# A change to a kernel

A Trainium2 kernel in raw Bass. Each change is traced through the code before it is run; then its result is given, and at the end why.

## The inputs

From the reference program:

~~~python
kernel_name = 'mk_flamingo_gated_d1_seqx_r4_b375f2'
~~~

The reference program's inputs, by name, type and shape:

~~~text
x: float32 [4, 512, 512]
ctx_1024: float32 [4, 512, 256]
g_xattn: float32 [1]
g_ffn: float32 [1]
L0_xattn_in_proj_w: float32 [512, 256]
L0_xattn_conv_w: float32 [512, 4]
L0_xattn_conv_b: float32 [512]
L0_xattn_x_proj_w: float32 [48, 512]
L0_xattn_dt_proj_w: float32 [512, 16]
L0_xattn_dt_proj_b: float32 [512]
L0_xattn_A_log: float32 [512, 16]
L0_xattn_D: float32 [512]
L0_ffn_W1: float32 [7, 512, 512]
L0_ffn_Wg: float32 [7, 512, 512]
L0_ffn_W2: float32 [7, 512, 512]
L0_ffn_Ws1: float32 [512, 512]
L0_ffn_Wsg: float32 [512, 512]
L0_ffn_Ws2: float32 [512, 512]
L0_ffn_gate_w: float32 [512, 7]
L0_ffn_gate_b: float32 [7]
L0_ffn_biases: float32 [7]
~~~

## The kernel

This version passes the check below. Parts that the changes do not touch are left out, as marked.

~~~python
from contextlib import ExitStack
import concourse.bass as bass
from concourse import mybir
F32 = mybir.dt.float32
F32R = mybir.dt.float32r
ALU = mybir.AluOpType
ACT = mybir.ActivationFunctionType
AX_X = mybir.AxisListType.X
P = 128
NAMES = ["x", "ctxT", "g_xattn", "g_ffn", "in_wT", "conv_w", "conv_b", "xproj_wT", "dt_wT", "dt_b", "A_log", "D",
         "W1", "Wg", "W2", "Ws1", "Wsg", "Ws2", "gate_w", "gate_b", "biases", "ident", "earlier"]
def gated_block(nc, t, out):
    NB, L, DI = t["x"].shape
    DM = t["ctxT"].shape[1]
    NE = t["W1"].shape[0]
    DS = t["A_log"].shape[1]
    DC = t["conv_w"].shape[1]
    DR = t["dt_wT"].shape[0]
    XP = DR + 2 * DS
    TOP_K = 3
    EPS = 1e-5
    T = DI // P
    KM = DM // P
    STEPS = NE + 1
    assert L == DI and t["W1"].shape[1:] == (DI, DI)
    assert DS == 16 and NE == 7 and NB >= 3
    xd_dram = nc.dram_tensor("xd_scratch", (NB, 2 * DS, L), F32, kind="Internal").ap()
    xin_dram = nc.dram_tensor("xin_scratch", (NB, P, T, L), F32, kind="Internal").ap()
    split_dram = nc.dram_tensor("split_scratch", (STEPS, 3, P, T, 2 * DI), F32, kind="Internal").ap()
    with ExitStack() as ctx:
        def sb(name, shape, dt=F32):
            return ctx.enter_context(nc.sbuf_tensor(name, shape, dt))
        def sem(name):
            return ctx.enter_context(nc.semaphore(name))
# ... lines 35 to 60 left out
        z2 = sb("z2", [P, T, L])
# ... lines 62 to 74 left out
        acc = sb("acc", [P, T, DI])
        x_hi = sb("x_hi", [P, T, L], F32R)
        x_lo = sb("x_lo", [P, T, L], F32R)
        h_tmp = [sb(f"h_tmp{i}", [P, L]) for i in range(2)]
        h_hi = sb("h_hi", [P, T, L], F32R)
        h_lo = sb("h_lo", [P, T, L], F32R)
# ... lines 81 to 89 left out
        coef = sb("coef", [P, T, NE])
        next_ctxT = acc[:, 0:KM]
        ps_h1 = [ctx.enter_context(nc.psum_tensor(f"ps_h1{i}", [P, L], F32)) for i in range(2)]
        ps_hg = ctx.enter_context(nc.psum_tensor("ps_hg", [P, L], F32))
        ps_y = [ctx.enter_context(nc.psum_tensor(f"ps_y{i}", [P, L], F32)) for i in range(3)]
        ps_mid = [ctx.enter_context(nc.psum_tensor(f"ps_mid{i}", [P, L], F32)) for i in range(2)]
        conv_ps = [ps_h1[0], ps_h1[1], ps_hg, ps_y[0]]
        first_y = conv_ps
        staged = [acc[:, KM + i, :] for i in range(2)]
        const_ld = sem("const_ld")
# ... lines 100 to 131 left out
        zvar = sem("zvar")
        mv_done = sem("mv_done")
        zrstd = sem("zrstd")
# ... lines 135 to 151 left out
        h1_done = sem("h1_done")
        hg_done = sem("hg_done")
        t_done = sem("t_done")
        m_done = sem("m_done")
        h_made = sem("h_made")
        hh_ready = sem("hh_ready")
        hl_ready = sem("hl_ready")
        y_done = sem("y_done")
        acc_done = sem("acc_done")
        w1h = sem("w1h")
        wgh = sem("wgh")
# ... lines 163 to 168 left out
        RING = len(bc_ld)
# ... lines 170 to 175 left out
        WARM_START, WARM_CONV, WARM_NORM = 9, 17, 29
        NCONST = 14
        def some(count):
            return not (isinstance(count, int) and count <= 0)
        def half(w, j, low):
            part = w_split[w][:, j, low * DI:(low + 1) * DI]
            return part.rearrange("p (k c) -> p k c", k=T) if w < 2 else part
# ... lines 183 to 187 left out
        FRONT = ["xproj", "init0", "dt0", "init1", "dt1", "ccols", "dt2", "init2", "dt3", "init3", "z0", "z1", "z2", "z3"]
        FIRST_FRONT = [name for name in FRONT if not name.startswith("init")]
        MID_FIRST = len(FIRST_FRONT) + T * DS + T
        MID_TURN = len(FRONT) + T * DS + T + 2
# ... lines 192 to 376 left out
        def _(pe):
            def three_passes(out_, lhs, rhs, sides, first, last):
                for q, (a, c) in enumerate(sides):
                    mm = pe.matmul(out_, lhs[a], rhs[c], start=first and q == 0, stop=last and q == len(sides) - 1)
                return mm
            def keep_warm(count, bank):
                for _ in range(count):
                    pe.matmul(bank[:], gw_hi[:, 0, :], gw_hi[:].rearrange("p k e -> p (k e)"),
                              start=True, stop=True).then_inc(warm, 1)
            def in_proj(m, et):
                context = next_ctxT if m % 2 else ctxT
                if m == 0:
                    bank = conv_ps[et]
                else:
                    bank = ps_y[1 + et % 2]
                    if T * (m - 1) + et >= 2:
                        pe.wait_ge(in_staged, T * (m - 1) + et - 1)
                    if et == 0:
# ... lines 395 to 398 left out
                for k in range(KM):
                    mm = pe.matmul(bank[:], in_w[:, k, et * P:(et + 1) * P], context[:, k, :],
                                   start=k == 0, stop=k == KM - 1)
                mm.then_inc(inproj_done, 1)
            def mid_free(bank, before):
                if some(before):
# ... lines 405 to 454 left out
            def router_columns(b):
                bank, before = mid_router(b, 0)
                mid_free(bank, before)
                for k in range(T):
                    mm = three_passes(ps_mid[bank][:], [gw_hi[:, k, :], gw_lo[:, k, :]], [x_hi[:, k, :], x_lo[:, k, :]],
                                      ((0, 0), (0, 1), (1, 0)), k == 0, k == T - 1)
                mm.then_inc(mid_done[bank], 1)
            def router_rows(b):
                bank, before = mid_router(b, 1)
                pe.wait_ge(mid_read[0], mid_router(b, 0)[1] + 1)
                mid_free(bank, before)
                for i in range(T):
                    mm = pe.matmul(ps_mid[bank][:, i * 8:i * 8 + NE], logits_T[:, i * P:(i + 1) * P], ident[0:NE, 0:NE],
                                   start=True, stop=True)
                mm.then_inc(mid_done[bank], 1)
            def weights_ready(w, step, j):
                if isinstance(step, int) and step < STEPS:
                    hi, lo = ((w1h, w1l), (wgh, wgl), (w2h, w2l))[w]
                    pe.wait_ge(hi, T * step + j + 1)
                    pe.wait_ge(lo, T * step + j + 1)
                else:
                    pe.wait_ge(split_ld[w][j], 16 * (step - STEPS + 1))
            def up(step, j):
                weights_ready(0, step, j)
                if j >= 2:
                    pe.wait_ge(m_done, T * step + j - 1)
                product(ps_h1[j % 2], 0, j).then_inc(h1_done, 1)
            def gate(step, j):
                weights_ready(1, step, j)
                if j >= 1:
                    pe.wait_ge(h_made, T * step + j)
                product(ps_hg, 1, j).then_inc(hg_done, 1)
            def product(ps, w, j):
                for k in range(T):
                    mm = three_passes(ps[:], [half(w, j, low)[:, k, :] for low in (0, 1)],
                                      [x_hi[:, k, :], x_lo[:, k, :]], ((0, 0), (0, 1), (1, 0)), k == 0, k == T - 1)
                return mm
            def down_high(step, tiles):
                for j in range(T):
                    pe.wait_ge(hh_ready, T * step + j + 1)
                    weights_ready(2, step, j)
                    for i in tiles:
                        three_passes(ps_y[i % 3][:], [h_hi[:, j, i * P:(i + 1) * P]], [half(2, j, 0), half(2, j, 1)],
                                     ((0, 0), (0, 1)), j == 0, False)
            def down_low(step, tiles):
                for i in tiles:
                    for j in range(T):
                        pe.wait_ge(hl_ready, T * step + j + 1)
                        mm = pe.matmul(ps_y[i % 3][:], h_lo[:, j, i * P:(i + 1) * P], half(2, j, 0),
                                       start=False, stop=j == T - 1)
                    mm.then_inc(y_done, 1)
            def step_(step, between=lambda g: None, before_down=None):
                for j in range(T):
                    up(step, j)
                    between(2 * j)
                    gate(step, j)
                    between(2 * j + 1)
                if some(step):
                    pe.wait_ge(acc_done, T * step)
                down_high(step, (0, 1))
                between(2 * T)
                down_low(step, (0, 1))
                between(2 * T + 1)
                down_high(step, (2,))
                down_low(step, (2,))
                between(2 * T + 2)
                pe.wait_ge(acc_done, T * step + 1)
                down_high(step, (3,))
                down_low(step, (3,))
                between(2 * T + 3)
            def shared_step(b, m=None):
                def between(g):
                    if g == 1:
                        router_columns(b)
                    if g == 3:
                        router_rows(b)
                    if m is not None:
                        front(m, *{5: ("xproj", "init0"), 6: ("dt0", "init1"), 7: ("dt1", "ccols"), 8: ("dt2", "init2"),
                                   9: ("dt3", "init3"), 10: ("z0", "z1")}.get(g, ()))
                pe.wait_ge(*taken(b, column_place(b, T - 1)))
                step_(STEPS * b, between)
            def state_sums(m, first):
                def between(g):
                    n = first + g // T
                    if 0 <= n < DS:
                        state_to_rows(m, n, g % T)
                return between
            def batch(b, m):
                shared_step(b, m)
                step_(STEPS * b + 1, lambda g: front(m, *{4: ("z2",), 5: ("z3",)}.get(g, ())))
                for e in range(2, NE):
                    step_(STEPS * b + e, state_sums(m, 3 * (e - 2)))
                step_(STEPS * b + NE, state_sums(m, DS - 1))
                x2_to_columns(m)
            pe.wait_ge(setup_v, 1)
            keep_warm(WARM_START, ps_h1[0])
# ... lines 551 to 576 left out
            with pe.Fori(1, NB - 1) as b:
                batch(b, b + 1)
            shared_step(NB - 1)
            with pe.Fori(1, STEPS) as e:
                step_(STEPS * (NB - 1) + e)
        @block.scalar
        def _(act):
            small = [
                (conv_w[:], t["conv_w"].rearrange("(t p) c -> p t c", p=P)),
# ... lines 586 to 591 left out
            ]
            def front_conv(m):
                if some(m):
                    act.wait_ge(bmul_done, 2 * DS * m)
                if some(m):
                    act.wait_ge(xin_ld, 16 * m)
                for et in range(T):
                    if not some(m):
                        act.wait_ge(inproj_done, et + 1)
                    act.activation(u[:, et, :], conv_in(m, et), ACT.Identity, bias=conv_b[:, et:et + 1],
                                   scale=conv_w[:, et, DC - 1:DC]).then_inc(tap0_done, 1)
            def front_tanh(m):
                if some(m):
                    act.wait_ge(scan_done, 2 * DS * m)
                for et in range(T):
                    act.wait_ge(conv_done, T * (DC - 1) * m + T * (DC - 2) + et + 1)
                    act.activation(dA[0][:, et, :], u[:, et, :], ACT.Tanh, scale=0.5).then_inc(ut_done, 1)
            def front_z(m, tiles):
                if some(m):
                    act.wait_ge(acc_done, T * (STEPS * (m - 1) + 1))
                for i in tiles:
                    bank, before = mid(m, front_place(m, f"z{i}"))
                    act.wait_ge(mid_done[bank], before + 1)
                    act.activation(z2[:, i, :], ps_mid[bank][:], ACT.Tanh, scale=0.5).then_inc(zt_ready, 1)
            def front_init(m, i):
                if i == 0 and some(m):
                    act.wait_ge(x1_ready, T * m)
                bank, before = mid(m, front_place(m, f"init{i}"))
                act.wait_ge(mid_done[bank], before + 1)
                act.activation(y_rows[:, i, :], ps_mid[bank][:], ACT.Copy).then_inc(mid_read[bank], 1)
# ... lines 622 to 632 left out
            def front_dt(m, et):
                if et == 0:
                    act.wait_ge(u_ready, T * (m + 1))
                bank, before = mid(m, front_place(m, f"dt{et}"))
                act.wait_ge(mid_done[bank], before + 1)
                act.activation(dA[0][:, et, :], ps_mid[bank][:], ACT.Abs, bias=dt_b[:, et:et + 1]).then_inc(dt_read, 1)
                act.activation(delta[:, et, :], ps_mid[bank][:], ACT.Relu, bias=dt_b[:, et:et + 1]).then_inc(mid_read[bank], 1)
                act.wait_ge(dt_read, T * m + et + 1)
                act.activation(dA[0][:, et, :], dA[0][:, et, :], ACT.Exp, scale=-1.0).then_inc(e_ready, 1)
            def front_ln(m, tiles):
                if 0 in tiles:
                    if some(m):
                        act.wait_ge(xh_ready, T * m)
                for et in tiles:
                    act.wait_ge(e_ready, T * m + et + 1)
                    act.activation(st[0][:, et, :], dA[0][:, et, :], ACT.Ln, bias=ones[:, 0:1]).then_inc(ln_ready, 1)
            def decay(m, n, et):
# ... lines 650 to 654 left out
                act.activation(dA[odd][:, et, 1:L], delta[:, et, 1:L], ACT.Exp,
                               scale=neg_A[:, et, n:n + 1]).then_inc(da_ready, 1)
            def decays(m, first, last):
                for q in range(first, last):
                    if q < T * DS:
                        decay(m, q // T, q % T)
            def first_scale(n, i):
# ... lines 662 to 664 left out
                act.wait_ge(mid_done[bank], before + 1)
                act.activation(y_rows[:, i, :], ps_mid[bank][:], ACT.Copy, scale=c_cols[:, i, n:n + 1]).then_inc(mid_read[bank], 1)
            def stage(m, et):
                bank, q = ps_y[1 + et % 2], T * (m - 1) + et
                if q >= 2:
                    act.wait_ge(xin_st[et % 2], 16 * (q // 2))
                act.wait_ge(inproj_done, T * m + et + 1)
                act.activation(staged[et % 2], bank[:], ACT.Copy).then_inc(in_staged, 1)
                act.wait_ge(in_staged, q + 1)
                act.dma_start(xin_dram[m][:, et, :], staged[et % 2]).then_inc(xin_st[et % 2], 16)
            def x_high(m):
                for i in range(T):
                    bank, before = mid(m, column_place(m, i))
                    act.wait_ge(mid_done[bank], before + 1)
                    ps = ps_mid[bank][:].rearrange("p (k l) -> p k l", k=T)
                    act.activation(x_hi[:, :, i * P:(i + 1) * P], ps, ACT.Copy).then_inc(xh_ready, 1)
            def router_exp(b):
                act.wait_ge(r_sub, b + 1)
                act.activation(probs[:], logits[:], ACT.Exp).then_inc(r_exp, 1)
            def router_columns(b):
                bank, before = mid_router(b, 0)
                act.wait_ge(mid_done[bank], before + 1)
                act.wait_ge(xd_st, 16 * (b + 1))
                act.activation(logits_T[:], ps_mid[bank][0:NE, :], ACT.Copy).then_inc(mid_read[bank], 1)
            def router_rows(b):
                bank, before = mid_router(b, 1)
                act.wait_ge(mid_done[bank], before + 1)
                if some(b):
                    act.wait_ge(r_exp, b)
                ps = ps_mid[bank][:, 0:8 * T].rearrange("p (i e) -> p i e", e=8)[:, :, 0:NE]
                act.activation(logits[:], ps, ACT.Copy).then_inc(mid_read[bank], 1)
            def split_hi(step, w, name, j):
                act.wait_ge(raw_ld[w], 16 * (step + 1))
                if some(step):
                    act.wait_ge(split_st[w][j], 16 * step)
                sel = (slice(None), slice(None), slice(j * P, (j + 1) * P)) if w < 2 else (slice(None), j)
                act.activation(half(w, j, 0), w_raw[w][sel], ACT.Copy).then_inc(name, 1)
            def up(step, between=None, split=True, after=None):
                for j in range(T):
                    act.wait_ge(h1_done, T * step + j + 1)
                    if j >= 2:
                        act.wait_ge(hl_ready, T * step + j - 1)
                    act.activation(h_tmp[j % 2][:], ps_h1[j % 2][:], ACT.Tanh, scale=0.5).then_inc(t_done, 1)
                    if split:
                        split_hi(step + 1, 0, w1h, j)
                    if between:
                        between(j)
                    act.wait_ge(h_made, T * step + j + 1)
                    act.activation(h_hi[:, j, :], h_tmp[j % 2][:], ACT.Copy).then_inc(hh_ready, 1)
                    if split:
                        split_hi(step + 1, 1, wgh, j)
                    if after:
                        after(j)
            def split_down(step, tiles=range(T)):
                for j in tiles:
                    split_hi(step, 2, w2h, j)
            def down(step):
                act.wait_ge(y_done, T * (step + 1))
                split_down(step + 1)
            def first_round(step):
                return isinstance(step, int) and step < STEPS
            def shared_step(b, m=None):
                def between(j):
                    if j == 3 and m is not None:
                        front_dt(m, 0)
                        front_init(m, 1)
                def after(j):
                    if j == 0:
                        if m is not None:
                            front_tanh(m)
                        router_columns(b)
                    if j == 1:
                        router_rows(b)
                    if m is None:
                        return
                    if j == 2:
                        front_xd(m)
                        front_init(m, 0)
                    if j == 3:
                        front_dt(m, 1)
                        front_ccols(m)
                        for et in range(2, T):
                            front_dt(m, et)
                            front_init(m, et)
                        front_ln(m, range(T))
                up(STEPS * b, between, first_round(STEPS * b), after)
                if first_round(STEPS * b):
                    down(STEPS * b)
            def routed_step(step, after=None):
                up(step, None, first_round(step + 1), after)
                if first_round(step + 1):
                    down(step)
            def batch(b, m):
                def first_routed(j):
                    if j == 0:
                        router_exp(b)
                        front_z(m, (0, 1))
                    if j == 1:
                        decays(m, 0, 2)
                    if j == 2:
                        front_z(m, (2, 3))
                        decays(m, 2, T)
                    if j == 3:
                        decays(m, T, 2 * T)
                if some(b):
                    store_out(b - 1)
                x_high(b)
                if b == 0:
                    front_conv(m)
                shared_step(b, m)
                routed_step(STEPS * b + 1, first_routed)
                for e in range(2, NE):
                    ahead = T * (3 * (e - 2) + 2)
                    routed_step(STEPS * b + e, lambda j: decays(m, ahead + 3 * j, ahead + 3 * (j + 1)))
                routed_step(STEPS * b + NE, lambda j: front_conv(m + 1) if j == T - 1 and m + 1 < NB else None)
            def store_out(b):
                act.wait_ge(acc_done, T * STEPS * (b + 1))
                act.dma_start(out[bass.ds(b, 1)].rearrange("a (i p) d -> p (a i) d", p=P), acc[:]).then_inc(out_st, 16)
            act.dma_start(in_w[:], t["in_wT"].rearrange("(k p) e -> p k e", p=P)).then_inc(in_w_ld, 16)
            for dst, src in small:
                act.dma_start(dst, src).then_inc(const_ld, 16)
            act.wait_ge(const_ld, 16 * NCONST)
            act.activation(gate_tanh[:], gates[:], ACT.Tanh).then_inc(setup_a, 1)
            act.activation(neg_A[:], neg_A[:], ACT.Exp).then_inc(setup_a, 1)
            front_conv(0)
# ... lines 790 to 819 left out
            x_high(NB - 1)
            shared_step(NB - 1)
            router_exp(NB - 1)
            with act.Fori(1, STEPS) as e:
                up(STEPS * (NB - 1) + e, split=False)
        @block.vector
        def _(dve):
            def front_conv(m, taps=range(DC - 1), between=None):
                for k in taps:
                    back_ = DC - 1 - k
                    for et in range(T):
                        if k == 0:
                            dve.wait_ge(tap0_done, T * m + et + 1)
                        else:
                            dve.wait_ge(conv_done, T * (DC - 1) * m + T * (k - 1) + et + 1)
                        dve.scalar_tensor_tensor(out=u[:, et, back_:L], in0=conv_in(m, et)[:, 0:L - back_],
                                                 scalar=conv_w[:, et, k:k + 1], in1=u[:, et, back_:L],
                                                 op0=ALU.mult, op1=ALU.add).then_inc(conv_done, 1)
                        if between and k == 1:
                            between(et)
# ... lines 840 to 920 left out
            def slot(m, n, r):
                if r == 0:
                    if n >= 2:
                        sum_rows(m, n - 2, T - 1)
                elif 1 <= n <= DS:
                    sum_rows(m, n - 1, r - 1)
                if n < DS:
                    (bmul if r % 2 == 0 else scan)(m, n, r // 2)
# ... lines 929 to 952 left out
            def x_low(m):
                for i in range(T):
                    bank, before = mid(m, column_place(m, i))
                    dve.wait_ge(xh_ready, T * m + i + 1)
                    cols = slice(i * P, (i + 1) * P)
                    dve.tensor_tensor(x_lo[:, :, cols], ps_mid[bank][:].rearrange("p (k l) -> p k l", k=T),
                                      x_hi[:, :, cols].bitcast(F32), ALU.subtract).then_inc(mid_read[bank], 1)
            def router(m, part):
# ... lines 961 to 1000 left out
                dve.scalar_tensor_tensor(out=coef[:], in0=coef[:], scalar=half_tgf[:, 0:1], in1=over(psum_[:]),
                                         op0=ALU.mult, op1=ALU.mult).then_inc(coef_ready, 1)
                dve.wait_ge(coef_ready, 2 * m + 2)
                assert done[0] == links
            def step_(step, e, between=lambda p: None):
                def add_out(i):
                    dve.wait_ge(y_done, T * step + i + 1)
                    if e is None:
                        scale, before = half_tgf[:, 0:1], x1
                    else:
                        dve.wait_ge(acc_done, T * step + i)
                        scale, before = coef[:, i, bass.ds(e, 1)], acc
                    dve.scalar_tensor_tensor(out=acc[:, i, :], in0=ps_y[i % 3][:], scalar=scale, in1=before[:, i, :],
                                             op0=ALU.mult, op1=ALU.add).then_inc(acc_done, 1)
                for j in range(T):
                    dve.wait_ge(t_done, T * step + j + 1)
                    dve.scalar_tensor_tensor(out=h_tmp[j % 2][:], in0=h_tmp[j % 2][:], scalar=1.0, in1=ps_h1[j % 2][:],
                                             op0=ALU.add, op1=ALU.mult).then_inc(m_done, 1)
                    between(2 * j)
                    dve.wait_ge(m_done, T * step + j + 1)
                    dve.wait_ge(hg_done, T * step + j + 1)
                    dve.tensor_tensor(h_tmp[j % 2][:], h_tmp[j % 2][:], ps_hg[:], ALU.mult).then_inc(h_made, 1)
                    between(2 * j + 1)
                between(2 * T)
                add_out(0)
                between(2 * T + 1)
                add_out(1)
                between(2 * T + 2)
                add_out(2)
                between(2 * T + 3)
                add_out(3)
            dve.memset(ones[:], 1.0)
            dve.memset(gw_hi[:].bitcast(F32), 0.0)
            dve.memset(gw_lo[:].bitcast(F32), 0.0)
# ... lines 1035 to 1037 left out
            dve.wait_ge(warm, WARM_START)
            dve.tensor_scalar(xproj_w[:], xproj_w[:], 0.5, None, ALU.mult).then_inc(setup_v, 1)
            dve.tensor_scalar(half_D[:], half_D[:], 0.5, None, ALU.mult).then_inc(setup_v, 1)
            dve.tensor_copy(gw_hi[:, :, 0:NE], gw_raw[:]).then_inc(setup_v, 1)
            dve.wait_ge(setup_v, 4)
# ... lines 1043 to 1075 left out
            def batch(b, m):
                x_low(b)
                def shared(p):
                    if p == 0:
                        front_conv(m, range(DC - 1) if b == 0 else (DC - 2,))
                    if p == 1:
                        front_silu(m)
                    if p == 2:
                        front_z_stats(m, range(T))
# ... lines 1085 to 1122 left out
                        front_conv(m + 1, (0,))
                    if p == 2 * T + 3 and m + 1 < NB:
                        front_conv(m + 1, (1,))
                step_(STEPS * b, None, shared)
                step_(STEPS * b + 1, 0, first_routed)
                for e in range(2, NE):
                    step_(STEPS * b + e, e - 1, lambda p: slot(m, 3 * (e - 2) + 1 + p // T, p % T))
                step_(STEPS * b + NE, NE - 1, last)
            for b in range(NB - 1):
                batch(b, b + 1)
            x_low(NB - 1)
            step_(STEPS * (NB - 1), None)
            router(NB - 1, 0)
            router(NB - 1, 1)
            with dve.Fori(0, NE) as e:
                step_(STEPS * (NB - 1) + e + 1, e)
        @block.gpsimd
        def _(pool):
            def power(sem_var, sem_rstd, m):
                pool.wait_ge(sem_var, m + 1)
                pool.tensor_tensor(rstd[:], var_eps[:], minus_half[:], ALU.pow).then_inc(sem_rstd, 1)
            def split_up(step, j):
                pool.wait_ge(w1h, T * step + j + 1)
                cols = slice(j * P, (j + 1) * P)
                pool.tensor_tensor(half(0, j, 1), w_raw[0][:, :, cols], half(0, j, 0).bitcast(F32),
                                   ALU.subtract).then_inc(w1l, 1)
            def h_low(step, j):
                pool.wait_ge(hh_ready, T * step + j + 1)
                pool.tensor_tensor(h_lo[:, j, :], h_tmp[j % 2][:], h_hi[:, j, :].bitcast(F32),
                                   ALU.subtract).then_inc(hl_ready, 1)
            def split_gate(step, j):
                pool.wait_ge(wgh, T * step + j + 1)
                cols = slice(j * P, (j + 1) * P)
                pool.tensor_tensor(half(1, j, 1), w_raw[1][:, :, cols], half(1, j, 0).bitcast(F32),
                                   ALU.subtract).then_inc(wgl, 1)
            def split_down(step, tiles=range(T)):
                for j in tiles:
                    pool.wait_ge(w2h, T * step + j + 1)
                    pool.tensor_tensor(half(2, j, 1), w_raw[2][:, j], half(2, j, 0).bitcast(F32),
                                       ALU.subtract).then_inc(w2l, 1)
            def step_(step, split=False, between=lambda j: None):
                for j in range(T):
                    if split:
                        split_up(step + 1, j)
                    h_low(step, j)
                    if split:
                        split_gate(step + 1, j)
                    between(j)
                if split:
                    split_down(step + 1)
            def batch(b, m):
                split = isinstance(b, int) and b == 0
                step_(STEPS * b, split, lambda j: power(zvar, zrstd, m) if j == 1 else None)
                if split:
                    for e in range(1, NE):
                        step_(STEPS * b + e, split)
                else:
                    with pool.Fori(1, NE) as e:
                        step_(STEPS * b + e)
                step_(STEPS * b + NE)
                power(x2var, x2rstd, m)
                pool.wait_ge(out_st, 16 * (b + 1))
            def part_of(w, j):
                return (slice(None), slice(None), slice(j * P, (j + 1) * P)) if w < 2 else (slice(None), j)
            def first_high(w, hi):
                pool.wait_ge(raw_ld[w], 16)
                for j in range(T):
                    pool.tensor_copy(half(w, j, 0), w_raw[w][part_of(w, j)]).then_inc(hi, 1)
            def first_low(w, hi, lo):
                for j in range(T):
                    sel = part_of(w, j)
                    pool.wait_ge(hi, j + 1)
                    pool.tensor_tensor(half(w, j, 1), w_raw[w][sel], half(w, j, 0).bitcast(F32), ALU.subtract).then_inc(lo, 1)
            pool.wait_ge(setup_v, 1)
            first_low(0, w1h, w1l)
            power(zvar, zrstd, 0)
            first_high(1, wgh)
            first_low(1, wgh, wgl)
            split_down(0)
            power(x2var, x2rstd, 0)
            batch(0, 1)
            with pool.Fori(1, NB - 1) as b:
                batch(b, b + 1)
            with pool.Fori(0, STEPS) as e:
                step_(STEPS * (NB - 1) + e)
def kernel(**inputs):
    import numpy as np
    import concourse.bacc as bacc
    from concourse.bass_utils import run_bass_kernel_spmd
    g = {k.replace("L0_xattn_", "").replace("L0_ffn_", ""): np.asarray(v) for k, v in inputs.items()}
    ne = g["W1"].shape[0]
    def columns(v):
        return v.reshape(-1, P).T
# ... lines 1216 to 1225 left out
    for name in NAMES:
        a = np.ascontiguousarray(arrays[name])
        fed[f"in_{name}_dram"] = a
        args[name] = nc.dram_tensor(f"in_{name}_dram", a.shape, mybir.dt.from_np(a.dtype), kind="ExternalInput").ap()
    out = nc.dram_tensor("out_dram", g["x"].shape, F32, kind="ExternalOutput").ap()
# ... lines 1231 to 1233 left out
~~~

## The check

Each version is built for the chip and then run in the instruction-level simulator with its race detector on. The run must end, and the outputs must be finite and agree with the reference within bounds. A version can fail by a data race, a semaphore race, a deadlock, NaN or inf, wrong values, a read of memory that it has not written, or a refusal by the build. The simulator fills memory that was never written with NaN and refuses most reads of bytes that still belong to an earlier tile.

## Change 1, to the kernel above

~~~diff
--- before.py
+++ after.py
@@ -90,10 +90,10 @@
         coef = sb("coef", [P, T, NE])
         next_ctxT = acc[:, 0:KM]
         ps_h1 = [ctx.enter_context(nc.psum_tensor(f"ps_h1{i}", [P, L], F32)) for i in range(2)]
-        ps_hg = ctx.enter_context(nc.psum_tensor("ps_hg", [P, L], F32))
-        ps_y = [ctx.enter_context(nc.psum_tensor(f"ps_y{i}", [P, L], F32)) for i in range(3)]
+        ps_hg = [ctx.enter_context(nc.psum_tensor(f"ps_hg{i}", [P, L], F32)) for i in range(2)]
+        ps_y = [ctx.enter_context(nc.psum_tensor(f"ps_y{i}", [P, L], F32)) for i in range(2)]
         ps_mid = [ctx.enter_context(nc.psum_tensor(f"ps_mid{i}", [P, L], F32)) for i in range(2)]
-        conv_ps = [ps_h1[0], ps_h1[1], ps_hg, ps_y[0]]
+        conv_ps = [*ps_h1, *ps_hg]
         first_y = conv_ps
         staged = [acc[:, KM + i, :] for i in range(2)]
         const_ld = sem("const_ld")
@@ -388,7 +388,7 @@
                 if m == 0:
                     bank = conv_ps[et]
                 else:
-                    bank = ps_y[1 + et % 2]
+                    bank = ps_y[et % 2]
                     if T * (m - 1) + et >= 2:
                         pe.wait_ge(in_staged, T * (m - 1) + et - 1)
                     if et == 0:
@@ -476,63 +476,60 @@
                     pe.wait_ge(split_ld[w][j], 16 * (step - STEPS + 1))
             def up(step, j):
                 weights_ready(0, step, j)
-                if j >= 2:
+                if some(T * step + j - 1):
                     pe.wait_ge(m_done, T * step + j - 1)
                 product(ps_h1[j % 2], 0, j).then_inc(h1_done, 1)
             def gate(step, j):
                 weights_ready(1, step, j)
-                if j >= 1:
-                    pe.wait_ge(h_made, T * step + j)
-                product(ps_hg, 1, j).then_inc(hg_done, 1)
+                if some(T * step + j - 1):
+                    pe.wait_ge(h_made, T * step + j - 1)
+                product(ps_hg[j % 2], 1, j).then_inc(hg_done, 1)
             def product(ps, w, j):
                 for k in range(T):
                     mm = three_passes(ps[:], [half(w, j, low)[:, k, :] for low in (0, 1)],
                                       [x_hi[:, k, :], x_lo[:, k, :]], ((0, 0), (0, 1), (1, 0)), k == 0, k == T - 1)
                 return mm
-            def down_high(step, tiles):
+            def down(step, i):
+                if some(T * step + i - 1):
+                    pe.wait_ge(acc_done, T * step + i - 1)
                 for j in range(T):
                     pe.wait_ge(hh_ready, T * step + j + 1)
                     weights_ready(2, step, j)
-                    for i in tiles:
-                        three_passes(ps_y[i % 3][:], [h_hi[:, j, i * P:(i + 1) * P]], [half(2, j, 0), half(2, j, 1)],
-                                     ((0, 0), (0, 1)), j == 0, False)
-            def down_low(step, tiles):
-                for i in tiles:
-                    for j in range(T):
-                        pe.wait_ge(hl_ready, T * step + j + 1)
-                        mm = pe.matmul(ps_y[i % 3][:], h_lo[:, j, i * P:(i + 1) * P], half(2, j, 0),
-                                       start=False, stop=j == T - 1)
-                    mm.then_inc(y_done, 1)
-            def step_(step, between=lambda g: None, before_down=None):
+                    three_passes(ps_y[i % 2][:], [h_hi[:, j, i * P:(i + 1) * P]], [half(2, j, 0), half(2, j, 1)],
+                                 ((0, 0), (0, 1)), j == 0, False)
                 for j in range(T):
+                    pe.wait_ge(hl_ready, T * step + j + 1)
+                    mm = pe.matmul(ps_y[i % 2][:], h_lo[:, j, i * P:(i + 1) * P], half(2, j, 0),
+                                   start=False, stop=j == T - 1)
+                mm.then_inc(y_done, 1)
+            def step_(step, ahead=True, between=lambda g: None):
+                for j in range(1, T):
                     up(step, j)
-                    between(2 * j)
+                    between(2 * j - 2)
                     gate(step, j)
-                    between(2 * j + 1)
-                if some(step):
-                    pe.wait_ge(acc_done, T * step)
-                down_high(step, (0, 1))
-                between(2 * T)
-                down_low(step, (0, 1))
-                between(2 * T + 1)
-                down_high(step, (2,))
-                down_low(step, (2,))
-                between(2 * T + 2)
-                pe.wait_ge(acc_done, T * step + 1)
-                down_high(step, (3,))
-                down_low(step, (3,))
-                between(2 * T + 3)
+                    between(2 * j - 1)
+                if ahead:
+                    up(step + 1, 0)
+                between(2 * T - 2)
+                if ahead:
+                    gate(step + 1, 0)
+                between(2 * T - 1)
+                for i in range(T):
+                    down(step, i)
+                    between(2 * T + i)
             def shared_step(b, m=None):
                 def between(g):
-                    if g == 1:
+                    if g == 0:
                         router_columns(b)
-                    if g == 3:
+                    if g == 2:
                         router_rows(b)
                     if m is not None:
-                        front(m, *{5: ("xproj", "init0"), 6: ("dt0", "init1"), 7: ("dt1", "ccols"), 8: ("dt2", "init2"),
-                                   9: ("dt3", "init3"), 10: ("z0", "z1")}.get(g, ()))
+                        front(m, *{3: ("xproj", "init0"), 4: ("dt0", "init1"), 5: ("dt1", "ccols"), 6: ("dt2", "init2"),
+                                   7: ("dt3", "init3"), 10: ("z0", "z1")}.get(g, ()))
                 pe.wait_ge(*taken(b, column_place(b, T - 1)))
-                step_(STEPS * b, between)
+                up(STEPS * b, 0)
+                gate(STEPS * b, 0)
+                step_(STEPS * b, True, between)
             def state_sums(m, first):
                 def between(g):
                     n = first + g // T
@@ -541,10 +538,10 @@
                 return between
             def batch(b, m):
                 shared_step(b, m)
-                step_(STEPS * b + 1, lambda g: front(m, *{4: ("z2",), 5: ("z3",)}.get(g, ())))
+                step_(STEPS * b + 1, True, lambda g: front(m, *{4: ("z2",), 5: ("z3",)}.get(g, ())))
                 for e in range(2, NE):
-                    step_(STEPS * b + e, state_sums(m, 3 * (e - 2)))
-                step_(STEPS * b + NE, state_sums(m, DS - 1))
+                    step_(STEPS * b + e, True, state_sums(m, 3 * (e - 2)))
+                step_(STEPS * b + NE, False, state_sums(m, DS - 1))
                 x2_to_columns(m)
             pe.wait_ge(setup_v, 1)
             keep_warm(WARM_START, ps_h1[0])
@@ -577,8 +574,9 @@
             with pe.Fori(1, NB - 1) as b:
                 batch(b, b + 1)
             shared_step(NB - 1)
-            with pe.Fori(1, STEPS) as e:
+            with pe.Fori(1, NE) as e:
                 step_(STEPS * (NB - 1) + e)
+            step_(STEPS * NB - 1, False)
         @block.scalar
         def _(act):
             small = [
@@ -665,7 +663,7 @@
                 act.wait_ge(mid_done[bank], before + 1)
                 act.activation(y_rows[:, i, :], ps_mid[bank][:], ACT.Copy, scale=c_cols[:, i, n:n + 1]).then_inc(mid_read[bank], 1)
             def stage(m, et):
-                bank, q = ps_y[1 + et % 2], T * (m - 1) + et
+                bank, q = ps_y[et % 2], T * (m - 1) + et
                 if q >= 2:
                     act.wait_ge(xin_st[et % 2], 16 * (q // 2))
                 act.wait_ge(inproj_done, T * m + et + 1)
@@ -699,40 +697,56 @@
                     act.wait_ge(split_st[w][j], 16 * step)
                 sel = (slice(None), slice(None), slice(j * P, (j + 1) * P)) if w < 2 else (slice(None), j)
                 act.activation(half(w, j, 0), w_raw[w][sel], ACT.Copy).then_inc(name, 1)
-            def up(step, between=None, split=True, after=None):
-                for j in range(T):
-                    act.wait_ge(h1_done, T * step + j + 1)
-                    if j >= 2:
-                        act.wait_ge(hl_ready, T * step + j - 1)
-                    act.activation(h_tmp[j % 2][:], ps_h1[j % 2][:], ACT.Tanh, scale=0.5).then_inc(t_done, 1)
-                    if split:
-                        split_hi(step + 1, 0, w1h, j)
-                    if between:
-                        between(j)
-                    act.wait_ge(h_made, T * step + j + 1)
-                    act.activation(h_hi[:, j, :], h_tmp[j % 2][:], ACT.Copy).then_inc(hh_ready, 1)
-                    if split:
-                        split_hi(step + 1, 1, wgh, j)
-                    if after:
-                        after(j)
+            def tanh(step, j):
+                act.wait_ge(h1_done, T * step + j + 1)
+                if some(T * step + j - 1):
+                    act.wait_ge(hl_ready, T * step + j - 1)
+                act.activation(h_tmp[j % 2][:], ps_h1[j % 2][:], ACT.Tanh, scale=0.5).then_inc(t_done, 1)
+            def h_high(step, j):
+                act.wait_ge(h_made, T * step + j + 1)
+                if j == 0 and some(step):
+                    act.wait_ge(y_done, T * step)
+                act.activation(h_hi[:, j, :], h_tmp[j % 2][:], ACT.Copy).then_inc(hh_ready, 1)
             def split_down(step, tiles=range(T)):
                 for j in tiles:
                     split_hi(step, 2, w2h, j)
-            def down(step):
-                act.wait_ge(y_done, T * (step + 1))
-                split_down(step + 1)
+            def split_front(step):
+                split_hi(step, 0, w1h, 0)
+                split_hi(step, 1, wgh, 0)
             def first_round(step):
                 return isinstance(step, int) and step < STEPS
+            def step_(step, ahead=True, between=lambda j: None, after=lambda j: None):
+                for j in range(1, T):
+                    tanh(step, j)
+                    if first_round(step + 1):
+                        split_hi(step + 1, 0, w1h, j)
+                    between(j)
+                    h_high(step, j)
+                    if first_round(step + 1):
+                        split_hi(step + 1, 1, wgh, j)
+                    after(j)
+                if ahead:
+                    tanh(step + 1, 0)
+                between(T)
+                if ahead:
+                    h_high(step + 1, 0)
+                if first_round(step + 1):
+                    split_down(step + 1)
+                if first_round(step + 2):
+                    split_front(step + 2)
             def shared_step(b, m=None):
                 def between(j):
-                    if j == 3 and m is not None:
+                    if m is None:
+                        return
+                    if j == 3:
                         front_dt(m, 0)
                         front_init(m, 1)
+                    if j == T:
+                        for et in range(2, T):
+                            front_dt(m, et)
+                            front_init(m, et)
+                        front_ln(m, range(T))
                 def after(j):
-                    if j == 0:
-                        if m is not None:
-                            front_tanh(m)
-                        router_columns(b)
                     if j == 1:
                         router_rows(b)
                     if m is None:
@@ -743,40 +757,40 @@
                     if j == 3:
                         front_dt(m, 1)
                         front_ccols(m)
-                        for et in range(2, T):
-                            front_dt(m, et)
-                            front_init(m, et)
-                        front_ln(m, range(T))
-                up(STEPS * b, between, first_round(STEPS * b), after)
-                if first_round(STEPS * b):
-                    down(STEPS * b)
-            def routed_step(step, after=None):
-                up(step, None, first_round(step + 1), after)
-                if first_round(step + 1):
-                    down(step)
+                tanh(STEPS * b, 0)
+                h_high(STEPS * b, 0)
+                if first_round(STEPS * b + 1):
+                    split_front(STEPS * b + 1)
+                if m is not None:
+                    front_tanh(m)
+                router_columns(b)
+                step_(STEPS * b, True, between, after)
             def batch(b, m):
-                def first_routed(j):
-                    if j == 0:
+                def ahead_1(j):
+                    if j == T:
+                        decays(m, T, 2 * T)
+                def after_1(j):
+                    if j == 1:
                         router_exp(b)
                         front_z(m, (0, 1))
-                    if j == 1:
+                    if j == 2:
                         decays(m, 0, 2)
-                    if j == 2:
+                    if j == 3:
                         front_z(m, (2, 3))
                         decays(m, 2, T)
-                    if j == 3:
-                        decays(m, T, 2 * T)
                 if some(b):
                     store_out(b - 1)
                 x_high(b)
                 if b == 0:
                     front_conv(m)
                 shared_step(b, m)
-                routed_step(STEPS * b + 1, first_routed)
+                step_(STEPS * b + 1, True, ahead_1, after_1)
                 for e in range(2, NE):
-                    ahead = T * (3 * (e - 2) + 2)
-                    routed_step(STEPS * b + e, lambda j: decays(m, ahead + 3 * j, ahead + 3 * (j + 1)))
-                routed_step(STEPS * b + NE, lambda j: front_conv(m + 1) if j == T - 1 and m + 1 < NB else None)
+                    def some_decays(j):
+                        first = T * (3 * (e - 2) + 2) + 3 * (j - 1)
+                        decays(m, first, first + 3)
+                    step_(STEPS * b + e, True, lambda j: some_decays(j) if j == T else None, some_decays)
+                step_(STEPS * b + NE, False, after=lambda j: front_conv(m + 1) if j == T - 1 and m + 1 < NB else None)
             def store_out(b):
                 act.wait_ge(acc_done, T * STEPS * (b + 1))
                 act.dma_start(out[bass.ds(b, 1)].rearrange("a (i p) d -> p (a i) d", p=P), acc[:]).then_inc(out_st, 16)
@@ -820,8 +834,9 @@
             x_high(NB - 1)
             shared_step(NB - 1)
             router_exp(NB - 1)
-            with act.Fori(1, STEPS) as e:
-                up(STEPS * (NB - 1) + e, split=False)
+            with act.Fori(1, NE) as e:
+                step_(STEPS * (NB - 1) + e)
+            step_(STEPS * NB - 1, False)
         @block.vector
         def _(dve):
             def front_conv(m, taps=range(DC - 1), between=None):
@@ -1002,7 +1017,16 @@
                                          op0=ALU.mult, op1=ALU.mult).then_inc(coef_ready, 1)
                 dve.wait_ge(coef_ready, 2 * m + 2)
                 assert done[0] == links
-            def step_(step, e, between=lambda p: None):
+            def hidden(step, j, between=None):
+                dve.wait_ge(t_done, T * step + j + 1)
+                dve.scalar_tensor_tensor(out=h_tmp[j % 2][:], in0=h_tmp[j % 2][:], scalar=1.0, in1=ps_h1[j % 2][:],
+                                         op0=ALU.add, op1=ALU.mult).then_inc(m_done, 1)
+                if between:
+                    between()
+                dve.wait_ge(m_done, T * step + j + 1)
+                dve.wait_ge(hg_done, T * step + j + 1)
+                dve.tensor_tensor(h_tmp[j % 2][:], h_tmp[j % 2][:], ps_hg[j % 2][:], ALU.mult).then_inc(h_made, 1)
+            def step_(step, e, ahead=True, between=lambda p: None):
                 def add_out(i):
                     dve.wait_ge(y_done, T * step + i + 1)
                     if e is None:
@@ -1010,25 +1034,19 @@
                     else:
                         dve.wait_ge(acc_done, T * step + i)
                         scale, before = coef[:, i, bass.ds(e, 1)], acc
-                    dve.scalar_tensor_tensor(out=acc[:, i, :], in0=ps_y[i % 3][:], scalar=scale, in1=before[:, i, :],
+                    dve.scalar_tensor_tensor(out=acc[:, i, :], in0=ps_y[i % 2][:], scalar=scale, in1=before[:, i, :],
                                              op0=ALU.mult, op1=ALU.add).then_inc(acc_done, 1)
-                for j in range(T):
-                    dve.wait_ge(t_done, T * step + j + 1)
-                    dve.scalar_tensor_tensor(out=h_tmp[j % 2][:], in0=h_tmp[j % 2][:], scalar=1.0, in1=ps_h1[j % 2][:],
-                                             op0=ALU.add, op1=ALU.mult).then_inc(m_done, 1)
-                    between(2 * j)
-                    dve.wait_ge(m_done, T * step + j + 1)
-                    dve.wait_ge(hg_done, T * step + j + 1)
-                    dve.tensor_tensor(h_tmp[j % 2][:], h_tmp[j % 2][:], ps_hg[:], ALU.mult).then_inc(h_made, 1)
-                    between(2 * j + 1)
-                between(2 * T)
-                add_out(0)
-                between(2 * T + 1)
-                add_out(1)
-                between(2 * T + 2)
-                add_out(2)
-                between(2 * T + 3)
-                add_out(3)
+                for j in range(1, T):
+                    hidden(step, j, lambda: between(2 * j - 2))
+                    between(2 * j - 1)
+                if ahead:
+                    hidden(step + 1, 0, lambda: between(2 * T - 2))
+                else:
+                    between(2 * T - 2)
+                between(2 * T - 1)
+                for i in range(T):
+                    between(2 * T + i)
+                    add_out(i)
             dve.memset(ones[:], 1.0)
             dve.memset(gw_hi[:].bitcast(F32), 0.0)
             dve.memset(gw_lo[:].bitcast(F32), 0.0)
@@ -1077,8 +1095,6 @@
                 x_low(b)
                 def shared(p):
                     if p == 0:
-                        front_conv(m, range(DC - 1) if b == 0 else (DC - 2,))
-                    if p == 1:
                         front_silu(m)
                     if p == 2:
                         front_z_stats(m, range(T))
@@ -1123,19 +1139,22 @@
                         front_conv(m + 1, (0,))
                     if p == 2 * T + 3 and m + 1 < NB:
                         front_conv(m + 1, (1,))
-                step_(STEPS * b, None, shared)
-                step_(STEPS * b + 1, 0, first_routed)
+                hidden(STEPS * b, 0, lambda: front_conv(m, range(DC - 1) if b == 0 else (DC - 2,)))
+                step_(STEPS * b, None, True, shared)
+                step_(STEPS * b + 1, 0, True, first_routed)
                 for e in range(2, NE):
-                    step_(STEPS * b + e, e - 1, lambda p: slot(m, 3 * (e - 2) + 1 + p // T, p % T))
-                step_(STEPS * b + NE, NE - 1, last)
+                    step_(STEPS * b + e, e - 1, True, lambda p: slot(m, 3 * (e - 2) + 1 + p // T, p % T))
+                step_(STEPS * b + NE, NE - 1, False, last)
             for b in range(NB - 1):
                 batch(b, b + 1)
             x_low(NB - 1)
+            hidden(STEPS * (NB - 1), 0)
             step_(STEPS * (NB - 1), None)
             router(NB - 1, 0)
             router(NB - 1, 1)
-            with dve.Fori(0, NE) as e:
+            with dve.Fori(0, NE - 1) as e:
                 step_(STEPS * (NB - 1) + e + 1, e)
+            step_(STEPS * NB - 1, NE - 1, False)
         @block.gpsimd
         def _(pool):
             def power(sem_var, sem_rstd, m):
@@ -1160,26 +1179,36 @@
                     pool.wait_ge(w2h, T * step + j + 1)
                     pool.tensor_tensor(half(2, j, 1), w_raw[2][:, j], half(2, j, 0).bitcast(F32),
                                        ALU.subtract).then_inc(w2l, 1)
-            def step_(step, split=False, between=lambda j: None):
-                for j in range(T):
-                    if split:
+            def first_round(step):
+                return isinstance(step, int) and step < STEPS
+            def split_front(step):
+                split_up(step, 0)
+                split_gate(step, 0)
+            def step_(step, ahead=True, between=lambda j: None):
+                for j in range(1, T):
+                    if first_round(step + 1):
                         split_up(step + 1, j)
                     h_low(step, j)
-                    if split:
+                    if first_round(step + 1):
                         split_gate(step + 1, j)
                     between(j)
-                if split:
+                if ahead:
+                    h_low(step + 1, 0)
+                if first_round(step + 1):
                     split_down(step + 1)
+                if first_round(step + 2):
+                    split_front(step + 2)
+            def shared_step(b, between=lambda j: None):
+                h_low(STEPS * b, 0)
+                if first_round(STEPS * b + 1):
+                    split_front(STEPS * b + 1)
+                step_(STEPS * b, True, between)
             def batch(b, m):
-                split = isinstance(b, int) and b == 0
-                step_(STEPS * b, split, lambda j: power(zvar, zrstd, m) if j == 1 else None)
-                if split:
-                    for e in range(1, NE):
-                        step_(STEPS * b + e, split)
-                else:
-                    with pool.Fori(1, NE) as e:
-                        step_(STEPS * b + e)
-                step_(STEPS * b + NE)
+                shared_step(b, lambda j: power(zvar, zrstd, m) if j == 1 else None)
+                step_(STEPS * b + 1)
+                for e in range(2, NE):
+                    step_(STEPS * b + e)
+                step_(STEPS * b + NE, False)
                 power(x2var, x2rstd, m)
                 pool.wait_ge(out_st, 16 * (b + 1))
             def part_of(w, j):
@@ -1200,11 +1229,12 @@
             first_low(1, wgh, wgl)
             split_down(0)
             power(x2var, x2rstd, 0)
-            batch(0, 1)
-            with pool.Fori(1, NB - 1) as b:
+            for b in range(NB - 1):
                 batch(b, b + 1)
-            with pool.Fori(0, STEPS) as e:
+            shared_step(NB - 1)
+            with pool.Fori(1, NE) as e:
                 step_(STEPS * (NB - 1) + e)
+            step_(STEPS * NB - 1, False)
 def kernel(**inputs):
     import numpy as np
     import concourse.bacc as bacc
~~~

### Trace

1. Hunks in order.
- PSUM: `ps_hg` becomes two banks, `ps_y` two, `conv_ps` is `[*ps_h1, *ps_hg]`.
- `in_proj` and `stage`: bank `ps_y[et % 2]`.
- PE: waits in `up` and `gate`, one `down(step, i)`, and `step_` runs `up`/`gate` of `(step + 1, 0)` before the downs; front slots renumbered; the final loop is peeled.
- ACT: `tanh`, `h_high`, `split_front`; tile 0 of the next step moves ahead; decays and front pieces are re-placed.
- DVE: `hidden`, `ahead`; slots p move one tile later; final loop peeled.
- Pool: same rotation, batches unrolled.

2. PSUM space. T=4 follows from `conv_ps[et]` having four entries and the four z tiles, so L=512 and one fp32 tile is 2048 bytes, one bank. The count is 2+2+2+2=8 of 8 banks, the same as 2+1+3+2. It fits.

3. Are the up banks reused safely? `up(step, j)` waits `m_done >= T*step + j - 1`. For step 1, j=0 that is 3, the third `hidden` (step 0, j=2), the last reader of `ps_h1[0]`. For j=1 it is 4 (step 0, j=3). For step 0, j=1 the value is 0 and `some` skips it. The tanh read precedes through `t_done`. `gate` waits `h_made >= T*step + j - 1`, likewise two tiles back on `ps_hg[j % 2]`. Closed.

4. Down banks. `down(step, i)` waits `acc_done >= T*step + i - 1`: step 1, i=0 gives 3, that is `add_out(2)` of step 0 on `ps_y[0]`; i=1 gives 4. Within a step i=2 gives T*step+1, `add_out(0)`. In step 0, i=0 and 1 have no such wait; are staged projections still in these banks? `stage` ends each read with `act.wait_ge(in_staged, q + 1)`. Stage must precede the acc writes, since its target is in `acc`; its call sites are left out. `down` waits `hh_ready`, issued by ACT after `x_high(0)`. Nothing printed contradicts the order.

5. Conv banks: `conv_ps[3]` is now `ps_hg[1]`, which `gate(0,1)` overwrites after `pe.wait_ge(*taken(b, column_place(b, T - 1)))`, hence after `x_low(0)`. The first y result feeds that. The warm-up calls at lines 551 to 576 are left out; whether any names `ps_hg` or `ps_y[2]` cannot be seen.

6. Is h storage overwritten while the downs still read it? `h_high(step + 1, 0)` waits `y_done >= T*(step+1)`, all four downs of the old step. Tiles 1..3 follow on ACT. Pool's `h_low(step + 1, 0)` waits `hh_ready`, so `h_lo` inherits it. `h_tmp[0]`: `tanh(step+1,0)` waits `hl_ready >= T*step+3`, j=2's low half, the last reader; j=1 waits T*step+4. Closed.

7. Does this rotation cycle? ACT stops at `h_high(step+1,0)` for y_done. PE downs need `hl_ready` T*step+4, which Pool's `h_low(step,3)` gave before its `h_low(step+1,0)`. DVE's `hidden(step+1,0)` needs `t_done`, from the tanh before that ACT wait, and `hg_done`, from a gate before the downs. Then `add_out` runs. No cycle.

8. Weight splits. Order on ACT and Pool: `split_front(1)`, then in step 0 tiles 1..3 of step 1, `split_down(1)`, `split_front(2)`. That is the old sequence of halves. Is half(0,0) of step 1 overwritten too early by `split_front(2)`? `tanh(1,0)` waited `h1_done` 5 and `h_high(1,0)` waited `h_made` 5, which follows the gate. W2 is covered by the y_done wait. Middle: `step_(5)` fronts step 7; `step_(6)` does its tiles 1..3 and W2; at 7, `first_round(8)` is false. Counts close. The sync engine's fetch order is left out; tile 0 of step+1 is now needed before the downs, a slot for which its old wait on `h1_done` of tile 0 would already be met, but that line is not shown.

9. Shared step slots. PE g=3 now lies after gate 2, where g=5 lay; 4 and 5 match old 6 and 7; g=6, 7 lie beside tile 0 of the next step. ACT's `between(T)` does dt2, dt3 and ln before `h_high(step+1,0)`, so a DVE wait on ln in slot 6 or 7 does not depend on that h_high. `router_columns` on ACT precedes `tanh(step,1)`; PE's g=0 follows `up(step,1)`, which needs `m_done` of the previous step only. `router_rows` at g=2 needs that ACT read, already earlier. Closed.

10. Pool's `power(zvar)` sits between `h_low(step,1)` and `h_low(step,2)`. `front_z_stats` is p=2, inside `hidden(step,2)`, whose tanh needs `hl_ready` T*step+1. Up to p=5 there is no cycle, since tanh 3 needs only T*step+2. A zvar made at p=6 or later would cycle through `tanh(step+1,0)`; mean_and_var's call is left out, though the stats call at p=2 suggests an early one.

11. State steps, e=2: DVE slots use n=1..3, decays n=2..4, three per call, at j=1,2,3 and T: indices 8..19, complete. If a decay buffer needs the scan two states back, the last group (4,1..3) needs scan(2, half 1) at p=7, after `hidden(step+1,0)`. ACT stands before `h_high(step+1,0)` and DVE needs only the earlier tanh, so it advances. Row sums: p=6 consumes g=5, p=7 consumes g=6; g=7 needs p=6's read, which lies before the `hg_done` wait. PE's gate for it is already issued. No cycle. Late closures are called at once, so e and j are right.

12. First routed step: `router_exp` moves to after j=1, DVE slot 0 moves inside `hidden(1)`; the shift is equal. z2 and z3 on PE follow up(3) and gate(3), ACT reads them after(3). Consistent.

13. Batch boundary: step 7 has `ahead` False. Pool waits `out_st` before `h_low` of the next batch, so no down completes and no `add_out` overwrites `acc` during the store. The final loops: PE, ACT, Pool run steps 1..6, DVE e=0..5 covers steps 1..6, then the last without ahead. Semaphore counts agree.

14. No printed line gives a fault. The riskiest access is the early rewrite of `h_hi[:, 0]`, closed by `act.wait_ge(y_done, T * step)`. What remains is a possible hang or build error through unseen sync or warm-up lines. The forecast is a pass.

Verdict before the run: it passes the check (chance of passing: 75 in 100).

### Result

The version passed the check. It also gave the right result on a Trainium2 chip.

## Why change 1 passed

A near version deadlocked:

~~~text
DeadlockException: Deadlock detected!
simulate(): machine quiescent with 33 timeline(s) still parked — deadlock:
  core 0 I-12224: parked on SemWait { wait: SyncWait { sync_type: semaphore, id: 163, ant_name: Some("w1h"), wait_mode: sem_ge_imm, wait_value: Some(6), wait_reg: None }, receive_overhead_ns: 35 }
  core 0 I-163: parked on SemWait { wait: SyncWait { sync_type: semaphore, id: 163, ant_name: Some("w1h"), wait_mode: sem_ge_imm, wait_value: Some(6), wait_reg: None }, receive_overhead_ns: 0 }
[cut]
~~~

From that version to this one:

~~~diff
--- before.py
+++ after.py
@@ -1096,6 +1096,4 @@
                 def shared(p):
                     if p == 0:
-                        front_conv(m, range(DC - 1) if b == 0 else (DC - 2,))
-                    if p == 1:
                         front_silu(m)
                     if p == 2:
@@ -1142,5 +1140,5 @@
                     if p == 2 * T + 3 and m + 1 < NB:
                         front_conv(m + 1, (1,))
-                hidden(STEPS * b, 0)
+                hidden(STEPS * b, 0, lambda: front_conv(m, range(DC - 1) if b == 0 else (DC - 2,)))
                 step_(STEPS * b, None, True, shared)
                 step_(STEPS * b + 1, 0, True, first_routed)
~~~

The riskiest spot is the shared step's conv hand-over. On ACT, `front_tanh(m)` stands after `h_high(STEPS * b, 0)` and before `tanh(step, 1)`. It waits on `conv_done`, which DVE's `front_conv` raises. The conv must therefore run before DVE asks for tile 1's tanh.

The line that ensures it is `hidden(STEPS * b, 0, lambda: front_conv(m, range(DC - 1) if b == 0 else (DC - 2,)))`. Of the step's tiles the conv then needs only tile 0's `t_done`, whose tanh ACT issues before `front_tanh(m)`; its `tap0_done` comes from ACT's `front_conv(m)`, which is earlier still.

In the near version the conv sat at `p == 0`, which the new `between(2 * j - 2)` places inside `hidden(step, 1)`, behind its `t_done >= 2`. DVE then waited for tile 1's tanh while ACT, in `front_tanh(1)`, waited for the conv: a cycle.

ACT's `split_hi(step + 1, 0, w1h, j)` for j=1 comes after that tanh. `split_front(1)` leaves `w1h` at 5 (4+0+1), so a wait for 6 (4+1+1) parks, as the message prints. The wait is likely that of Pool's `split_up(1, 1)`; the printed part of the message names no engine.

Before the change, `between(0)` ran inside tile 0 and `front_tanh` in `after(0)`, so the order held. The rule comes from the code: an in-order stream cannot pass a wait whose increment depends on its own later work.

The trace in hindsight. The forecast was right, but the trace never tested the deciding order: step 9 closed the shared step without mentioning `front_tanh` or `conv_done`, and step 1 left out that `front_conv` moved into tile 0's `hidden`. Steps 3 and 6 closed the up, gate and h-buffer reuse soundly, step 4 the down banks apart from the staged projections, and step 7 the order of the main rotation. 

Steps 4, 5, 8, 10 and 11 rested partly on left-out lines: stage calls, `taken` and the warm-up calls, the sync engine's fetches, `mean_and_var`, and the waits in `decay`, `scan` and `sum_rows`. The result settles those doubts for this version: the simulator run ended without a race or deadlock, and the chip run gave the right result.

To carry over. When a software-pipelining change moves tile 0 ahead and renumbers the callback slots, recheck each cross-engine hand-over in the moved slots: the producer's slot must not wait for a tile that the consumer engine issues only after its own wait for that producer.
